# A change to a kernel

A Trainium2 kernel in raw Bass for eight cores. Each change is traced through the code before it is run; then its result is given, and at the end why.

## The inputs

From the reference program:

~~~python
kernel_name = 'mk_conv_preact_d2_conv_nhwc256_b5a441'
_drawn_inputs = setup_inputs
def setup_inputs(seed: int = 0):
    np.random.seed(seed)
    _w = jnp.asarray
    def _rec_inputs():
        import jax
        import jax.numpy as jnp
        _gk = jax.random.key(seed)
        x = -8.268e-05 + 0.9999 * jax.random.normal(jax.random.fold_in(_gk, 1), (16, 112, 112, 256), jnp.float32)
        return x
    x = _rec_inputs()
    def _L0_conv_setup():
        import jax, jax.numpy as jnp
        import numpy as np
        @jax.custom_vjp
        def ste_sign(x):
            return jnp.where(x >= 0, jnp.ones((), x.dtype), -jnp.ones((), x.dtype))
        def _ste_fwd(x):
            return (ste_sign(x), x)
        def _ste_bwd(x, g):
            return (g * (jnp.abs(x) <= 1).astype(g.dtype),)
        ste_sign.defvjp(_ste_fwd, _ste_bwd)
        key = jax.random.key(seed)
        k1, k2 = jax.random.split(key)
        x = jax.random.normal(k1, (16, 112, 112, 256), dtype=jnp.float32)
        kernel = jax.random.normal(k2, (3, 3, 256, 1), dtype=jnp.float32) * 0.1
        return {'x': x, 'kernel': kernel}
    _L0_conv_all = _L0_conv_setup()
    _L0_conv_in = {k: v for k, v in _L0_conv_all.items() if k in ('kernel', )}
    del _L0_conv_all
    def _L1_conv_setup():
        import jax, jax.numpy as jnp
        import numpy as np
        @jax.custom_vjp
        def ste_sign(x):
            return jnp.where(x >= 0, jnp.ones((), x.dtype), -jnp.ones((), x.dtype))
        def _ste_fwd(x):
            return (ste_sign(x), x)
        def _ste_bwd(x, g):
            return (g * (jnp.abs(x) <= 1).astype(g.dtype),)
        ste_sign.defvjp(_ste_fwd, _ste_bwd)
        key = jax.random.key(seed)
        k1, k2 = jax.random.split(key)
        x = jax.random.normal(k1, (16, 112, 112, 256), dtype=jnp.float32)
        kernel = jax.random.normal(k2, (3, 3, 256, 1), dtype=jnp.float32) * 0.1
        return {'x': x, 'kernel': kernel}
    _L1_conv_all = _L1_conv_setup()
    _L1_conv_in = {k: v for k, v in _L1_conv_all.items() if k in ('kernel', )}
    del _L1_conv_all
    return {
        "x": x,
        "L0_conv_kernel": _L0_conv_in["kernel"],
        "L1_conv_kernel": _L1_conv_in["kernel"],
    }
def setup_inputs(seed=0):
    import zlib
    import numpy as np
    out = dict(_drawn_inputs(seed))
    spreads = {}
    factors = {}
    for name, (base, spread) in spreads.items():
        noise = np.random.default_rng([zlib.crc32(name.encode()), seed]).standard_normal(out[name].shape)
        drawn = base * np.exp(spread * noise) if base else spread * noise
        out[name] = jnp.asarray(drawn.astype(out[name].dtype))
    for name, factor in factors.items():
        out[name] = (out[name] * factor).astype(out[name].dtype)
    return out
~~~

## The kernel

This version passes the check below.

~~~python
from contextlib import ExitStack
import numpy as np
import concourse.bass as bass
from concourse import mybir
from concourse.bass_utils import run_bass_kernel_spmd
ALU = mybir.AluOpType
ACT = mybir.ActivationFunctionType
F32 = mybir.dt.float32
BF16 = mybir.dt.bfloat16
FP8 = mybir.dt.float8e4
U32 = mybir.dt.uint32
BYTE = mybir.dt.uint8
NCORES = 8
N, H, W, C = 16, 112, 112, 256
GROUP = 8
CC = C // NCORES
GROUPS = CC // GROUP
ITEMS = GROUPS * N
LAYERS = 2
TAPS = 3
M = 128
PITCH = H + 1
BAND_ROW = TAPS * PITCH
LAYER_BANDS = GROUP * BAND_ROW
GROUP_BANDS = LAYERS * LAYER_BANDS
FIRST_BANDS = LAYER_BANDS + M - PITCH
REGION = GROUP_BANDS + M - PITCH + 1
ROW_W = M + REGION
BAND_RING = 2
COPIES = 28
PAIR = 2
PAIRS = ITEMS // PAIR
GROUP_PAIRS = N // PAIR
BUFFERS = 15
FETCHED = 8
SLOTS = 2
SLOT_PITCH = 256
MEAN1_AT = PAIR * W
MEANS0_AT = MEAN1_AT + PAIR
HALVES = 2
HALF = GROUP // HALVES
BANK_CHANNELS = 512 // SLOT_PITCH
LEAD = 4
PLACE_PAIR, STORE_ROWS_PAIR, LOAD_BANDS_PAIR = 0, 1, 3
WARM_UP = (56, 10, 4)
RING = 2
SUMS = 8
HALVED = 1
CONSTANTS = 10
FIRST_FILLS = 4
AVERAGERS = 2
GAPS = 3
DMA = 16
STEEP = 2.0 ** 120
def twice(half_word):
    return float(np.array([half_word << 16 | half_word], np.uint32).view(np.float32)[0])
def sign_conv_kernel(nc, x, k, out):
    band_rows = nc.dram_tensor("band_rows", [COPIES, GROUPS, ROW_W], BYTE, kind="Internal").ap()
    with ExitStack() as ctx:
        def sb(name, shape, dt):
            return ctx.enter_context(nc.sbuf_tensor(name, shape, dt))
        def sem(name):
            return ctx.enter_context(nc.semaphore(name))
        pairs = sb("pairs", [H, BUFFERS, GROUP, PAIR, W], F32)
        bands = sb("bands", [H + 1, BAND_RING, REGION], FP8)
        signs = [sb(f"signs{layer}", [H + 1, RING, GROUP, PAIR, W + 2], BF16) for layer in range(LAYERS)]
        unread = [sb(f"unread{layer}", [H, RING, GROUP, W], BF16) for layer in range(LAYERS)]
        pair_sums = sb("pair_sums", [H, SUMS, 2 * PAIR], F32)
        means = sb("means", [H, SLOTS, 2 * PAIR], F32)
        conv_sums = sb("conv_sums", [H, SUMS, PAIR], F32)
        compared = sb("compared", [H, GROUP, W], BF16)
        steep = sb("steep", [H, GROUP, W], BF16)
        averager = sb("averager", [H, H], F32)
        minus_averager = sb("minus_averager", [H, H], F32)
        idle = sb("idle", [H, M], BF16)
        probe = sb("probe", [H, 1], BF16)
        row_taps = sb("row_taps", [COPIES, GROUPS, GROUP, LAYERS, TAPS, TAPS], F32)
        rows = sb("rows", [COPIES, ROW_W], FP8)
        taps = sb("taps", [LAYERS * CC, TAPS, TAPS], F32)
        tap_sums = sb("tap_sums", [LAYERS * CC, 3, TAPS], F32)
        sum_rows = sb("sum_rows", [LAYERS * CC, BAND_ROW + 1], FP8)
        slots = ctx.enter_context(nc.psum_tensor("slots", [M, SLOTS, GROUP, SLOT_PITCH], F32))
        idle_set = sem("idle_set")
        rows_cleared = sem("rows_cleared")
        constants_set = sem("constants_set")
        first_ones_set = sem("first_ones_set")
        row_taps_loaded = sem("row_taps_loaded")
        row_taps_signed = sem("row_taps_signed")
        taps_placed = sem("taps_placed")
        taps_loaded = sem("taps_loaded")
        taps_signed = sem("taps_signed")
        tap_sums_ready = sem("tap_sums_ready")
        sum_rows_ready = sem("sum_rows_ready")
        rows_stored = sem("rows_stored")
        layer1_loaded = sem("layer1_loaded")
        bands_loaded = [sem(f"bands_loaded{g}") for g in range(GROUPS)]
        loaded = [sem(f"loaded{b}") for b in range(BUFFERS)]
        stored = [sem(f"stored{b}") for b in range(BUFFERS)]
        image_sum_ready = sem("image_sum_ready")
        conv_sum_ready = sem("conv_sum_ready")
        own_mean0_ready = sem("own_mean0_ready")
        totals_ready = sem("totals_ready")
        means_ready = sem("means_ready")
        means_taken = sem("means_taken")
        compared_ready = sem("compared_ready")
        steep_ready = sem("steep_ready")
        first_sign0_ready = sem("first_sign0_ready")
        sign0_ready = sem("sign0_ready")
        conv0_ready = sem("conv0_ready")
        sign1_ready = sem("sign1_ready")
        conv1_ready = sem("conv1_ready")
        added = sem("added")
        def pair(p):
            return pairs[:, p % BUFFERS, :, :, :]
        def item(i):
            return pairs[:, i // PAIR % BUFFERS, :, i % PAIR, :]
        def channels_of(half):
            return slice(half * HALF, (half + 1) * HALF)
        def slot_of(i):
            j = i % PAIR
            return slots[0:H, i // PAIR % SLOTS, :, j * W:(j + 1) * W]
        def means1_and_carried(p):
            return slots[0:H, p % SLOTS, 0, MEAN1_AT:MEANS0_AT + PAIR]
        def means1(p):
            return slots[0:H, p % SLOTS, 0, MEAN1_AT:MEANS0_AT]
        def minus_mean1(i):
            return means[:, i // PAIR % SLOTS, i % PAIR:i % PAIR + 1]
        def own_mean0(i):
            return slots[0:H, i // PAIR, i % PAIR * BANK_CHANNELS, MEANS0_AT:MEANS0_AT + 1]
        def minus_mean0(i):
            at = PAIR + i % PAIR
            return means[:, i // PAIR % SLOTS, at:at + 1]
        def image_sums(p):
            return pair_sums[:, (p - SLOTS) % SUMS, PAIR:2 * PAIR]
        def image_sum(i):
            return image_sums(i // PAIR)[:, i % PAIR:i % PAIR + 1]
        def sign_of(layer, i, channels):
            return signs[layer][0:H, i // PAIR % RING, channels, i % PAIR, 1:W + 1]
        def halved(p):
            return p >= PAIRS - HALVED
        def place_taps(g):
            row = rows[:, M:M + GROUP_BANDS].rearrange("r (l c d t) -> r l c d t", l=LAYERS, d=TAPS, t=PITCH)
            for dy in range(TAPS):
                nc.vector.tensor_scalar(row[:, :, :, :, TAPS - 1 - dy],
                                        row_taps[:, g, :, :, dy, :].rearrange("r c l d -> r l c d"),
                                        -4.0, None, ALU.mult, saturate=False).then_inc(taps_placed, 1)
        def load_bands(queue, g, first, end, signal):
            for h in range(0, H, COPIES):
                src = bass.AP(band_rows.tensor, g * ROW_W + M + 1 - h + first,
                              [[GROUPS * ROW_W - 1, COPIES], [1, end - first]])
                queue.dma_start(bands[h:h + COPIES, g % BAND_RING, first:end].bitcast(BYTE), src).then_inc(signal, DMA)
        def load_sums(queue, g):
            for layer in range(LAYERS):
                channel = layer * CC + g * GROUP
                where = bands[H:H + 1, g % BAND_RING, layer * LAYER_BANDS:(layer + 1) * LAYER_BANDS]
                queue.dma_start(where.bitcast(BYTE).rearrange("p (c t) -> p c t", c=GROUP),
                                sum_rows[channel:channel + GROUP, 0:BAND_ROW].bitcast(BYTE)
                                ).then_inc(bands_loaded[g], DMA)
        block = ctx.enter_context(nc.Block())
        @block.sync
        def _(sp):
            def load(p):
                if p >= BUFFERS:
                    sp.wait_ge(stored[p % BUFFERS], p // BUFFERS * DMA)
                sp.dma_start(pair(p), x[p]).then_inc(loaded[p % BUFFERS], DMA)
            def store(p, channels):
                sp.dma_start(out[p, :, channels, :, :], pair(p)[:, channels, :, :]).then_inc(stored[p % BUFFERS], DMA)
            def store_rows(g):
                sp.wait_ge(taps_placed, TAPS * (g + 1))
                sp.dma_start(band_rows[:, g, :], rows[:, :].bitcast(BYTE)).then_inc(rows_stored, DMA)
            sp.dma_start(row_taps[:, :, :, :, :, :].rearrange("r g c l a b -> r (g c l a b)"),
                         bass.AP(k.tensor, 0, [[0, COPIES], [1, CC * LAYERS * TAPS * TAPS]])
                         ).then_inc(row_taps_loaded, DMA)
            load(0)
            store_rows(0)
            load(1)
            sp.wait_ge(sum_rows_ready, 3)
            load_sums(sp, 0)
            sp.wait_ge(constants_set, GAPS)
            sp.wait_ge(rows_stored, DMA)
            load_bands(sp, 0, FIRST_BANDS, REGION - 1, layer1_loaded)
            for p in range(2, FETCHED):
                load(p)
            for p in range(PAIRS):
                if halved(p):
                    for half in range(HALVES):
                        sp.wait_ge(added, HALVES * p + half + 1)
                        store(p, channels_of(half))
                else:
                    sp.wait_ge(added, HALVES * (p + 1))
                    store(p, slice(0, GROUP))
                if p + FETCHED < PAIRS:
                    load(p + FETCHED)
                g = p // GROUP_PAIRS + 1
                if g < GROUPS and p % GROUP_PAIRS == STORE_ROWS_PAIR:
                    store_rows(g)
                if g < GROUPS and p % GROUP_PAIRS == LOAD_BANDS_PAIR:
                    sp.wait_ge(rows_stored, DMA * (g + 1))
                    if g >= BAND_RING:
                        sp.wait_ge(conv1_ready, HALVES * GROUP_PAIRS * (g - 1))
                    load_bands(sp, g, 0, REGION - 1, bands_loaded[g])
                    load_sums(sp, g)
            for b in range(BUFFERS):
                sp.wait_ge(stored[b], sum(HALVES if halved(p) else 1 for p in range(PAIRS) if p % BUFFERS == b) * DMA)
        @block.gpsimd
        def _(pool):
            mean = 1.0 / (H * W * GROUP)
            fills = [(averager[:, :], mean), (minus_averager[:, :], -mean),
                     (bands[96:H + 1, :, GROUP_BANDS:].bitcast(F32), 0.0),
                     (signs[0][96:H + 1, 1, :, :, :].bitcast(F32), twice(0xBF80))]
            fills += [(signs[1][96:H + 1, r, :, :, :].bitcast(F32), twice(0x3F80)) for r in range(RING)]
            fills += [(signs[layer][0:H, :, :, :, edge:edge + 1], beside)
                      for layer, beside in enumerate((-0.5, 0.5)) for edge in (0, W + 1)]
            for count, (where, value) in enumerate(fills):
                if count == FIRST_FILLS:
                    pool.wait_ge(taps_placed, TAPS)
                    pool.wait_ge(first_ones_set, 1)
                if count:
                    pool.wait_ge(constants_set, count)
                nc.gpsimd.memset(where, value).then_inc(constants_set, 1)
            def clip0(i):
                nc.gpsimd.tensor_scalar(sign_of(0, i, slice(0, GROUP)), (compared if i % PAIR else steep)[:, :, :],
                                        0.0, -1.0, ALU.min, ALU.max).then_inc(sign0_ready, 1)
            def total(p):
                pool.wait_ge(conv_sum_ready, PAIR * (p + 1))
                if p >= SUMS:
                    pool.wait_ge(means_ready, p - SUMS + 1)
                nc.gpsimd.tensor_tensor(pair_sums[:, p % SUMS, 0:PAIR], image_sums(p), conv_sums[:, p % SUMS, :],
                                        ALU.add).then_inc(totals_ready, 1)
            total(0)
            for p in range(PAIRS - 1):
                if p + SLOTS < PAIRS:
                    even, odd = (p + SLOTS) * PAIR, (p + SLOTS) * PAIR + 1
                    pool.wait_ge(means_taken, p + 1)
                    if p:
                        pool.wait_ge(sign0_ready, PAIR * p)
                    nc.gpsimd.tensor_scalar(steep[:, :, :], item(even), minus_mean0(even), STEEP,
                                            ALU.add, ALU.mult).then_inc(steep_ready, 1)
                    pool.wait_ge(conv0_ready, p + 1)
                    pool.wait_ge(steep_ready, p + 1)
                    clip0(even)
                    pool.wait_ge(compared_ready, p + 1)
                    clip0(odd)
                total(p + 1)
        @block.scalar
        def _(act):
            def sum_image(i):
                p = i // PAIR
                if i % PAIR == 0:
                    act.wait_ge(loaded[p % BUFFERS], (p // BUFFERS + 1) * DMA)
                if p >= SUMS:
                    act.wait_ge(totals_ready, p - SUMS + 1)
                if i >= RING:
                    act.wait_ge(image_sum_ready, i - RING + 1)
                nc.scalar.activation(unread[0][:, i % RING, :, :], item(i), ACT.Copy, scale=-1.0,
                                     accum_out=image_sum(i)).then_inc(image_sum_ready, 1)
            def sum_conv(i):
                p = i // PAIR
                act.wait_ge(conv0_ready, p + 1)
                if p >= SUMS:
                    act.wait_ge(totals_ready, p - SUMS + 1)
                if i >= RING:
                    act.wait_ge(conv_sum_ready, i - RING + 1)
                nc.scalar.activation(unread[1][:, i % RING, :, :], slot_of(i), ACT.Copy,
                                     accum_out=conv_sums[:, p % SUMS, i % PAIR:i % PAIR + 1]).then_inc(conv_sum_ready, 1)
            def compare(i):
                p = i // PAIR - SLOTS
                act.wait_ge(means_taken, p + 1)
                if p:
                    act.wait_ge(sign0_ready, PAIR * p)
                nc.scalar.activation(compared[:, :, :], item(i), ACT.Sign, bias=minus_mean0(i)).then_inc(compared_ready, 1)
            for layer in range(LAYERS):
                act.dma_start(taps[layer * CC:(layer + 1) * CC, :, :], k[:, layer, :, :]).then_inc(taps_loaded, DMA)
            act.wait_ge(idle_set, 1)
            nc.scalar.activation(probe[:, :], idle[:, 0:1], ACT.Sign)
            sum_image(0)
            act.wait_ge(constants_set, GAPS)
            act.wait_ge(rows_stored, DMA)
            load_bands(act, 0, 0, FIRST_BANDS, bands_loaded[0])
            summed = SLOTS * PAIR
            for i in range(1, summed):
                sum_image(i)
            for p in range(PAIRS):
                for j in range(PAIR):
                    sum_conv(p * PAIR + j)
                end = min(summed + 2 * PAIR, (p + 1 + LEAD) * PAIR, ITEMS)
                for i in range(summed, end):
                    sum_image(i)
                summed = end
                if p + SLOTS < PAIRS:
                    compare((p + SLOTS) * PAIR + 1)
        @block.vector
        def _(dve):
            nc.vector.memset(idle[:, :].bitcast(U32), 0).then_inc(idle_set, 1)
            nc.vector.memset(rows[:, :].bitcast(U32), 0).then_inc(rows_cleared, 1)
            dve.wait_ge(row_taps_loaded, DMA)
            nc.vector.tensor_scalar(row_taps[:, 0, :, :, :, :], row_taps[:, 0, :, :, :, :], 0.0, 0.5, ALU.is_ge, ALU.subtract
                                    ).then_inc(row_taps_signed, 1)
            dve.wait_ge(rows_cleared, 1)
            dve.wait_ge(row_taps_signed, 1)
            place_taps(0)
            nc.vector.memset(signs[0][96:H + 1, 0, :, :, :].bitcast(F32), twice(0xBF80)).then_inc(first_ones_set, 1)
            dve.wait_ge(taps_loaded, LAYERS * DMA)
            nc.vector.tensor_scalar(taps[:, :, :], taps[:, :, :], 0.0, 0.5,
                                    ALU.is_ge, ALU.subtract).then_inc(taps_signed, 1)
            dve.wait_ge(taps_signed, 1)
            upper, lower, whole = (tap_sums[:, s, :] for s in range(3))
            nc.vector.tensor_tensor(upper, taps[:, 0, :], taps[:, 1, :], ALU.add).then_inc(tap_sums_ready, 1)
            nc.vector.tensor_tensor(lower, taps[:, 1, :], taps[:, 2, :], ALU.add).then_inc(tap_sums_ready, 1)
            dve.wait_ge(tap_sums_ready, 2)
            nc.vector.tensor_tensor(whole, upper, taps[:, 2, :], ALU.add).then_inc(tap_sums_ready, 1)
            dve.wait_ge(tap_sums_ready, 3)
            sums = sum_rows[:, 0:BAND_ROW].rearrange("c (d t) -> c d t", d=TAPS)
            nc.vector.tensor_scalar(sums, whole.unsqueeze(2).broadcast_to([LAYERS * CC, TAPS, PITCH]),
                                    2.0, None, ALU.mult, saturate=False).then_inc(sum_rows_ready, 1)
            dve.wait_ge(sum_rows_ready, 1)
            nc.vector.tensor_scalar(sums[:, :, 0], lower, 2.0, None, ALU.mult,
                                    saturate=False).then_inc(sum_rows_ready, 1)
            nc.vector.tensor_scalar(sums[:, :, H - 1], upper, 2.0, None, ALU.mult,
                                    saturate=False).then_inc(sum_rows_ready, 1)
            nc.vector.tensor_scalar(row_taps[:, 1:, :, :, :, :], row_taps[:, 1:, :, :, :, :], 0.0, 0.5, ALU.is_ge, ALU.subtract
                                    ).then_inc(row_taps_signed, 1)
            dve.wait_ge(first_ones_set, 1)
            def sign0(i):
                dve.wait_ge(own_mean0_ready, i + 1)
                nc.vector.tensor_scalar(sign_of(0, i, slice(0, GROUP)), item(i), own_mean0(i), 1.0,
                                        ALU.is_ge, ALU.subtract).then_inc(first_sign0_ready, 1)
            def take_means(p):
                dve.wait_ge(means_ready, p + 1)
                if p + SLOTS < PAIRS:
                    nc.vector.tensor_copy(means[:, p % SLOTS, :], means1_and_carried(p)).then_inc(means_taken, 1)
                else:
                    nc.vector.tensor_copy(means[:, p % SLOTS, 0:PAIR], means1(p)).then_inc(means_taken, 1)
            def bit1(p, half):
                if p >= RING:
                    dve.wait_ge(conv1_ready, HALVES * (p - RING + 1))
                channels = channels_of(half)
                for i in range(p * PAIR, (p + 1) * PAIR):
                    nc.vector.scalar_tensor_tensor(sign_of(1, i, channels), slot_of(i)[:, channels, :], minus_mean1(i),
                                                   item(i)[:, channels, :], ALU.subtract, ALU.is_le).then_inc(sign1_ready, 1)
            def add(p, half):
                dve.wait_ge(conv1_ready, HALVES * p + half + 1)
                channels = channels_of(half)
                where = pair(p)[:, channels, :, :]
                taken = slots[0:H, p % SLOTS, channels, 0:PAIR * W].rearrange("h c (j w) -> h c j w", j=PAIR)
                nc.vector.tensor_tensor(where, where, taken, ALU.subtract).then_inc(added, 1)
            for i in range(SLOTS * PAIR):
                sign0(i)
            for p in range(PAIRS):
                take_means(p)
                dve.wait_ge(means_taken, p + 1)
                for half in range(HALVES):
                    bit1(p, half)
                for half in range(HALVES):
                    add(p, half)
                g = p // GROUP_PAIRS + 1
                if g < GROUPS and p % GROUP_PAIRS == PLACE_PAIR:
                    dve.wait_ge(row_taps_signed, 2)
                    dve.wait_ge(rows_stored, DMA * g)
                    place_taps(g)
        @block.tensor
        def _(pe):
            def warm_up(count):
                for _ in range(count):
                    nc.tensor.matmul(slots[:, SLOTS - 1, GROUP - 1, 0:M], idle[:, :], idle[:, :], start=True, stop=True,
                                     skip_group_check=True)
            def bring_own_mean0(i):
                pe.wait_ge(image_sum_ready, i + 1)
                nc.tensor.matmul(own_mean0(i), minus_averager[:, :], image_sum(i),
                                 start=True, stop=True, skip_group_check=True).then_inc(own_mean0_ready, 1)
            def bring_means(p):
                pe.wait_ge(totals_ready, p + 1)
                if p + SLOTS < PAIRS:
                    pe.wait_ge(image_sum_ready, (p + SLOTS + 1) * PAIR)
                    where, what = means1_and_carried(p), pair_sums[:, p % SUMS, :]
                else:
                    where, what = means1(p), pair_sums[:, p % SUMS, 0:PAIR]
                nc.tensor.matmul(where, averager[:, :], what,
                                 start=False, stop=True, skip_group_check=True).then_inc(means_ready, 1)
            def conv(layer, p, half, channels=None):
                g = p // GROUP_PAIRS
                channels = channels or range(half * HALF, (half + 1) * HALF)
                if layer == 1:
                    pe.wait_ge(sign1_ready, (HALVES * p + half + 1) * PAIR)
                elif p < SLOTS:
                    pe.wait_ge(first_sign0_ready, (p + 1) * PAIR)
                else:
                    pe.wait_ge(sign0_ready, (p - SLOTS + 1) * PAIR)
                    pe.wait_ge(added, HALVES * (p - SLOTS) + half + 1)
                if p == 0 and half == 0:
                    pe.wait_ge(constants_set, CONSTANTS)
                    if layer == 1:
                        pe.wait_ge(layer1_loaded, H // COPIES * DMA)
                if layer == 0 and p % GROUP_PAIRS == 0 and half == 0:
                    pe.wait_ge(bands_loaded[g], (H // COPIES + LAYERS) * DMA)
                for c in channels:
                    for dx in range(TAPS):
                        at = ((layer * GROUP + c) * TAPS + dx) * PITCH
                        last = nc.tensor.matmul(
                            slots[:, p % SLOTS, c, 0:PAIR * W], bands[:, g % BAND_RING, at:at + M],
                            signs[layer][:, p % RING, c, :, dx:dx + W],
                            start=(layer == 0 and c % BANK_CHANNELS == 0 and dx == 0),
                            stop=(layer == 1 and dx == TAPS - 1), skip_group_check=True)
                if layer == 1:
                    last.then_inc(conv1_ready, 1)
                elif channels.stop == GROUP:
                    last.then_inc(conv0_ready, 1)
            pe.wait_ge(idle_set, 1)
            warm_up(WARM_UP[0])
            pe.wait_ge(constants_set, AVERAGERS)
            bring_own_mean0(0)
            warm_up(WARM_UP[1])
            bring_own_mean0(1)
            warm_up(WARM_UP[2])
            conv(0, 0, 0)
            conv(0, 0, 1)
            bring_own_mean0(2)
            bring_own_mean0(3)
            conv(0, 1, 0)
            conv(0, 1, 1)
            bring_means(0)
            for p in range(PAIRS):
                conv(1, p, 0)
                conv(1, p, 1)
                if p + SLOTS < PAIRS:
                    conv(0, p + SLOTS, 0, range(0, BANK_CHANNELS))
                if p + 1 < PAIRS:
                    bring_means(p + 1)
                if p + SLOTS < PAIRS:
                    conv(0, p + SLOTS, 0, range(BANK_CHANNELS, HALF))
                    conv(0, p + SLOTS, 1)
def build_program():
    nc = bass.Bass("TRN2", target_bir_lowering=False)
    x = nc.dram_tensor("x", [PAIRS, H, GROUP, PAIR, W], F32, kind="ExternalInput").ap()
    k = nc.dram_tensor("k", [CC, LAYERS, TAPS, TAPS], F32, kind="ExternalInput").ap()
    out = nc.dram_tensor("out", [PAIRS, H, GROUP, PAIR, W], F32, kind="ExternalOutput").ap()
    sign_conv_kernel(nc, x, k, out)
    return nc
def kernel(x, L0_conv_kernel, L1_conv_kernel):
    x = np.asarray(x).reshape(N // PAIR, PAIR, H, W, NCORES, GROUPS, GROUP).transpose(4, 5, 0, 2, 6, 1, 3)
    x = np.ascontiguousarray(x).reshape(NCORES, PAIRS, H, GROUP, PAIR, W)
    k = np.stack([np.asarray(a).reshape(TAPS, TAPS, C).transpose(2, 0, 1)
                  for a in (L0_conv_kernel, L1_conv_kernel)], axis=1)
    in_maps = [{"x": x[c], "k": np.ascontiguousarray(k[c * CC:(c + 1) * CC])} for c in range(NCORES)]
    res = run_bass_kernel_spmd(build_program(), in_maps, core_ids=list(range(NCORES)))
    out = np.stack([res.results[c]["out"] for c in range(NCORES)])
    out = out.reshape(NCORES, GROUPS, N // PAIR, H, GROUP, PAIR, W).transpose(2, 5, 3, 6, 0, 1, 4)
    return np.ascontiguousarray(out).reshape(N, H, W, C)
~~~

## The check

Each version is built for the chip and then run in the instruction-level simulator with its race detector on. The run must end, and the outputs must be finite and agree with the reference within bounds. A version can fail by a data race, a semaphore race, a deadlock, NaN or inf, wrong values, a read of memory that it has not written, or a refusal by the build. The simulator fills memory that was never written with NaN and refuses most reads of bytes that still belong to an earlier tile. The race detector takes semaphore waits and drains, with what follows from them, as order. Queue order serves between TensorE's matmuls and transposes, except in the row-tile case below; on another engine it does not order a compute instruction's write after an earlier compute instruction's read, whatever the distance. It also counts as data races, when nothing orders them, two engines on one PSUM bank and 32-partition quadrant, reads included; two matmuls from different row tiles of one tiling mode into one bank and quadrant; and two Pool instructions in which different Q7 cores both read or both write the same 16 partitions, the cores being counted from each operand's start partition. A wait on an engine's compute instruction covers its earlier compute instructions. Most reads of SBUF or PSUM bytes last written under another tensor's name are refused, padding included.

## Change 1, to the kernel above

~~~diff
--- before.py
+++ after.py
@@ -39,13 +39,16 @@
 MEANS0_AT = MEAN1_AT + PAIR
 HALVES = 2
 HALF = GROUP // HALVES
+BIT_PARTS = (range(0, 2), range(2, 4), range(4, 8))
 BANK_CHANNELS = 512 // SLOT_PITCH
 LEAD = 4
 PLACE_PAIR, STORE_ROWS_PAIR, LOAD_BANDS_PAIR = 0, 1, 3
-WARM_UP = (56, 10, 4)
+WARM_UP = (34, 9, 5, 5, 7)
+LAST_WARM_UP = 4
+WARM_W = 512
 RING = 2
 SUMS = 8
-HALVED = 1
+HALVED = 2
 CONSTANTS = 10
 FIRST_FILLS = 4
 AVERAGERS = 2
@@ -72,7 +75,7 @@
         steep = sb("steep", [H, GROUP, W], BF16)
         averager = sb("averager", [H, H], F32)
         minus_averager = sb("minus_averager", [H, H], F32)
-        idle = sb("idle", [H, M], BF16)
+        idle = sb("idle", [H, WARM_W], BF16)
         probe = sb("probe", [H, 1], BF16)
         row_taps = sb("row_taps", [COPIES, GROUPS, GROUP, LAYERS, TAPS, TAPS], F32)
         rows = sb("rows", [COPIES, ROW_W], FP8)
@@ -331,10 +334,10 @@
                     nc.vector.tensor_copy(means[:, p % SLOTS, :], means1_and_carried(p)).then_inc(means_taken, 1)
                 else:
                     nc.vector.tensor_copy(means[:, p % SLOTS, 0:PAIR], means1(p)).then_inc(means_taken, 1)
-            def bit1(p, half):
+            def bit1(p, part):
                 if p >= RING:
                     dve.wait_ge(conv1_ready, HALVES * (p - RING + 1))
-                channels = channels_of(half)
+                channels = slice(part.start, part.stop)
                 for i in range(p * PAIR, (p + 1) * PAIR):
                     nc.vector.scalar_tensor_tensor(sign_of(1, i, channels), slot_of(i)[:, channels, :], minus_mean1(i),
                                                    item(i)[:, channels, :], ALU.subtract, ALU.is_le).then_inc(sign1_ready, 1)
@@ -349,9 +352,11 @@
             for p in range(PAIRS):
                 take_means(p)
                 dve.wait_ge(means_taken, p + 1)
-                for half in range(HALVES):
-                    bit1(p, half)
-                for half in range(HALVES):
+                for part in BIT_PARTS:
+                    bit1(p, part)
+                if p == PAIRS - 1:
+                    add(p - 1, HALVES - 1)
+                for half in range(HALVES - 1 if p == PAIRS - 2 else HALVES):
                     add(p, half)
                 g = p // GROUP_PAIRS + 1
                 if g < GROUPS and p % GROUP_PAIRS == PLACE_PAIR:
@@ -362,8 +367,13 @@
         def _(pe):
             def warm_up(count):
                 for _ in range(count):
-                    nc.tensor.matmul(slots[:, SLOTS - 1, GROUP - 1, 0:M], idle[:, :], idle[:, :], start=True, stop=True,
-                                     skip_group_check=True)
+                    nc.tensor.matmul(slots[:, SLOTS - 1, GROUP - BANK_CHANNELS:GROUP, :].rearrange("m c w -> m (c w)"),
+                                     idle[:, 0:M], idle[:, :], start=True, stop=True, skip_group_check=True)
+            def keep_warm(slot, count):
+                for _ in range(count):
+                    nc.tensor.matmul(slots[:, slot, 0:BANK_CHANNELS, 0:PAIR * W], idle[:, 0:M],
+                                     idle[:, 0:BANK_CHANNELS * PAIR * W].rearrange("h (c w) -> h c w", c=BANK_CHANNELS),
+                                     start=False, stop=True, skip_group_check=True)
             def bring_own_mean0(i):
                 pe.wait_ge(image_sum_ready, i + 1)
                 nc.tensor.matmul(own_mean0(i), minus_averager[:, :], image_sum(i),
@@ -381,7 +391,8 @@
                 g = p // GROUP_PAIRS
                 channels = channels or range(half * HALF, (half + 1) * HALF)
                 if layer == 1:
-                    pe.wait_ge(sign1_ready, (HALVES * p + half + 1) * PAIR)
+                    parts = [count for count, part in enumerate(BIT_PARTS) if part.start in channels]
+                    pe.wait_ge(sign1_ready, (len(BIT_PARTS) * p + parts[0] + 1) * PAIR)
                 elif p < SLOTS:
                     pe.wait_ge(first_sign0_ready, (p + 1) * PAIR)
                 else:
@@ -394,6 +405,8 @@
                 if layer == 0 and p % GROUP_PAIRS == 0 and half == 0:
                     pe.wait_ge(bands_loaded[g], (H // COPIES + LAYERS) * DMA)
                 for c in channels:
+                    if layer == 1 and c > channels.start and c in [part.start for part in BIT_PARTS]:
+                        pe.wait_ge(sign1_ready, (len(BIT_PARTS) * p + parts[1] + 1) * PAIR)
                     for dx in range(TAPS):
                         at = ((layer * GROUP + c) * TAPS + dx) * PITCH
                         last = nc.tensor.matmul(
@@ -416,8 +429,10 @@
             conv(0, 0, 1)
             bring_own_mean0(2)
             bring_own_mean0(3)
+            warm_up(WARM_UP[3])
             conv(0, 1, 0)
             conv(0, 1, 1)
+            keep_warm(1, WARM_UP[4])
             bring_means(0)
             for p in range(PAIRS):
                 conv(1, p, 0)
@@ -426,6 +441,9 @@
                     conv(0, p + SLOTS, 0, range(0, BANK_CHANNELS))
                 if p + 1 < PAIRS:
                     bring_means(p + 1)
+                if p == PAIRS - 2:
+                    pe.wait_ge(added, HALVES * p + 1)
+                    keep_warm(p % SLOTS, LAST_WARM_UP)
                 if p + SLOTS < PAIRS:
                     conv(0, p + SLOTS, 0, range(BANK_CHANNELS, HALF))
                     conv(0, p + SLOTS, 1)
~~~

### Trace

**Step 1, the hunks in order.**
- Constants: `BIT_PARTS` is three channel ranges (0-1, 2-3, 4-7). `WARM_UP` gets five entries, `LAST_WARM_UP = 4`, `WARM_W = 512`, and `HALVED` goes from 1 to 2.
- `idle` widens to `[H, 512]` BF16.
- `bit1` takes a part, so `sign1_ready` rises 6 per pair instead of 4.
- The DVE loop moves `add(30, 1)` into trip 31, after the bits of pair 31.
- `warm_up` writes the whole last bank of slot 1. `keep_warm` is new and accumulates zeros into channels 0-1 of a slot.
- `conv` gets new `sign1_ready` thresholds, plus an inner wait.
- `warm_up(WARM_UP[3])` and `keep_warm(1, 7)` are added before `bring_means(0)`.
- At p = 30 there is a wait on `added` and `keep_warm(0, 4)`.

**Step 2, sizes and banks.** GROUPS = 4, ITEMS = 64, PAIRS = 32. A slot is 8 × 256 × 4 = 8 KiB, four banks, so slot 0 is banks 0-3 and slot 1 is banks 4-7, two channels to a bank. MEAN1_AT = 224 and MEANS0_AT = 226. `idle` grows by 768 bytes per partition. The large tensors are pairs 107520, bands 10880, signs 14592, unread 7168 and rows 5568, and the whole stays near 155 KB, far from the limit. `idle` is filled by `nc.vector.memset(idle[:, :].bitcast(U32), 0)` over its new width, and PE waits `idle_set` before reading it.

**Step 3, operands of the new matmuls.** `warm_up`: stationary `idle[:, 0:M]` is 112 × 128, moving 112 × 512, output channels 6-7 joined into 512 contiguous fp32, exactly bank 7. `keep_warm`: moving 112 × (2 × 224) = 448 columns, output `[128, 2, 224]` inside one bank. Both legal. K of 112 or 113 takes all row groups everywhere, so no row tiles differ.

**Step 4, does a warm-up destroy live data?** `own_mean0(2)` lies in slot 1 channel 0 (bank 4) and `own_mean0(3)` in channel 2 (bank 5). `warm_up` touches bank 7 only. At `WARM_UP[3]` nothing has been placed in bank 7 and nobody reads it. `conv(0, 1, 1)` later starts channel 6 with `start=True`, which overwrites its columns and clears the bank's bits, so channel 7 overwrites too.

**Step 5, values after `keep_warm(1, 7)`.** `conv(0, 1, 0)` set the bits of columns 0:224 of channels 0 and 1 on all 128 partitions. With `start=False` the zero product adds 0. Columns 224:228 are not addressed, so their bits stay clear and `bring_means(1)` still overwrites there. `stop=True` changes nothing: the Trainium skill's PSUM page says `last_mm` has no observable effect. `conv(1, 1, 0)` then keeps accumulating.

**Step 6, is `keep_warm(1, 7)` racing a reader of bank 4?** `conv0_ready` reaches 2 at the last matmul of `conv(0, 1, 1)`, before `keep_warm`. `sum_conv(2)` waits only `conv0_ready` ≥ 2 and `conv_sum_ready` ≥ 1, and reads slot 1 with channels 0-1. By those waits alone, PE writes while ACT reads. The ACT program, however, runs trip p = 0 first: `sum_conv(0)`, `sum_conv(1)`, images, then `compare(5)`, whose `act.wait_ge(means_taken, p + 1)` needs 1. That comes from `take_means(0)`, which waits `means_ready` ≥ 1, incremented by `bring_means(0)`, issued after `keep_warm` on PE. MATMULs complete in program order. `sum_conv(2)` is behind that wait, so the order exists. On DVE, `sign0(2)` and `sign0(3)` read banks 4 and 5 earlier; `conv(0, 1, 0)` waits `first_sign0_ready` ≥ 4, which precedes `keep_warm`. `bit1(1)` and `take_means(1)` follow `means_ready` ≥ 2. No cycle either: `bring_means(0)` needs `total(0)`, which needs only `sum_conv(0)` and `sum_conv(1)`.

**Step 7, new thresholds.** p = 0: half 0 waits (0 + 0 + 1) × 2 = 2; at c = 2 it waits (0 + 1 + 1) × 2 = 4; half 1 has parts = [2] and waits 6. Middle p = 10: 62, 64, 66, against DVE counts 60 + 2, 4, 6. Last p = 31: 188, 190, 192 = 6 × 32. In half 1 no c > 4 is a part start, so `parts[1]` is never indexed. In layer 0 the first term of the condition is false.

**Step 8, bank overlap of the finer parts.** While PE writes channels 0-1 (first bank), DVE may read channels 2-3 (second) or 4-7 (third, fourth). The c = 2 wait closes the second bank and the half-1 wait the last two. `take_means(p)` reads the first bank at column 224, and every `bit1` follows `dve.wait_ge(means_taken, p + 1)`, so it is over before PE starts.

**Step 9, write-after-read on DVE.** `add(p, 0)` overwrites channels 0-3 that `bit1` parts 0 and 1 read. It waits `conv1_ready` ≥ 2p + 1, incremented after PE passed the c = 2 wait, so both parts are covered. `add(p, 1)` is covered by the third threshold. `signs1` reuse keeps `conv1_ready` ≥ 2(p − 1). `means[:, p % 2]` was read by `bit1(p − 2)`; `means_ready` ≥ p + 1 follows `conv(1, p − 2, 1)`, which waited for all parts.

**Step 10, the tail.** Trip 30 ends with `add(30, 0)`: `added` = 61. Trip 31: `take_means(31)`, bits (needing `conv1_ready` ≥ 60), `add(30, 1)` = 62, `add(31, 0)` = 63, `add(31, 1)` = 64. PE after `conv(1, 30, 1)` issues `bring_means(31)`, then waits `added` ≥ 61, which needs only `conv1_ready` ≥ 61, already issued. `keep_warm(0, 4)` writes bank 0 after `add(30, 0)` finished reading banks 0-1; `add(30, 1)` reads banks 2-3 and trip 31 reads slot 1. No deadlock, no shared bank. The final `conv` layer-0 wait is `added` ≥ 60, unaffected.

**Step 11, stores.** Pairs 30 and 31 go in halves at 61, 62, 63, 64, matching the add order. Buffer 0 holds pairs 0, 15, 30: 1 + 1 + 2 = 4 increments, the same sum the last wait forms with `halved(p)`; buffer 1 likewise. `load(30)` and `load(31)` waited 32 before those stores existed, so no increments mix.

**Step 12, weighing.** The riskiest new access is `keep_warm(1, 7)` on bank 4, issued after `conv0_ready` had released that slot. It is closed by `act.wait_ge(means_taken, p + 1)` in `compare(5)`, ahead of `sum_conv(2)`. The tail write is closed by `pe.wait_ge(added, HALVES * p + 1)`. No fault was found, so a pass is forecast.

Verdict before the run: it passes the check (chance of passing: 93 in 100).

### Result

The version passed the check. It also gave the right result on a Trainium2 chip.

## Why change 1 passed

A near version read memory that it had not written, or went out of bounds:

~~~text
RuntimeError: Attempt to read data for psum tensor slots (id: 1) accessed memory that's partially uninitialized
~~~

From that version to this one:

~~~diff
--- before.py
+++ after.py
@@ -372,6 +372,7 @@
             def keep_warm(slot, count):
                 for _ in range(count):
-                    nc.tensor.matmul(slots[:, slot, 0:BANK_CHANNELS, :].rearrange("m c w -> m (c w)"),
-                                     idle[:, 0:M], idle[:, :], start=False, stop=True, skip_group_check=True)
+                    nc.tensor.matmul(slots[:, slot, 0:BANK_CHANNELS, 0:PAIR * W], idle[:, 0:M],
+                                     idle[:, 0:BANK_CHANNELS * PAIR * W].rearrange("h (c w) -> h c w", c=BANK_CHANNELS),
+                                     start=False, stop=True, skip_group_check=True)
             def bring_own_mean0(i):
                 pe.wait_ge(image_sum_ready, i + 1)
~~~

The most fragile new access is `keep_warm(1, WARM_UP[4])`. It runs with `start=False` over bank 4 while that bank holds partial sums.

The passing lines address `0:PAIR * W`, columns 0 to 223 of channels 0 and 1. `conv(0, 1, 0)` has just written every one of them, so their written-bits are set and zero products add nothing. Columns 224 to 255 of each channel stay out, so `bring_means(1)` still finds its columns' bits clear and overwrites.

The near version addressed `slots[:, slot, 0:BANK_CHANNELS, :]`, all 512 columns. In bank 4 most of columns 224 to 255 had never been written; `own_mean0(2)` had filled only column 226 of channel 0. Its message names `slots` and "partially uninitialized" memory. Likely the tail `keep_warm(0, 4)` is the one refused: by the PSUM page `bring_means(30)` set the bits of columns 224 and 225 of bank 0 on whole quadrants while it wrote only partitions 0 to 111, so a `start=False` write to all 128 partitions adds there onto memory never written.

By the PSUM page a matmul without `first_mm` overwrites where the bit is clear, so the chip would likely store zeros there. That near version on a chip is not run.

Order holds too: ACT reaches `sum_conv(2)` only after `compare(5)` waits on `means_taken`, which follows `bring_means(0)`, issued behind `keep_warm`. At the tail `pe.wait_ge(added, HALVES * p + 1)` asks for 61, so `add(30, 0)` has left bank 0.

The trace in hindsight. The forecast was right. Step 5 noted that columns 224 to 227 "are not addressed" and that the addressed 224 columns per channel had their bits set. Step 6 gave the order on bank 4 and step 10 the order at the tail; the thresholds 188, 190, 192 and the wait for 61 recount correctly. Step 6 leaves out that `bring_means(0)` also waits for `image_sum_ready` at 6; ACT sums images 4 to 7 before `compare(5)`, so no cycle arises. Step 12 ranked only the ordering risk and did not name the column range. The simulator pass settles the race and deadlock doubts for the checker; the chip run separately gave right values.

To carry over. When filler matmuls with `start=False` go onto a live PSUM bank, check that every addressed column was already written, on every addressed partition, with its bit set, and that every reader of that bank is ordered before or after them.
